# A change to a kernel

A Trainium2 kernel in raw Bass. Each change is traced through the code before it is run; then its result is given, and at the end why.

## The inputs

From the reference program:

~~~python
kernel_name = 'mk_gps_d1_gnn_r8_a14c37'
~~~

The reference program's inputs, by name, type and shape:

~~~text
x: float32 [1250, 768]
src: int32 [40000]
dst: int32 [40000]
L0_gnn_W1: float32 [768, 1024]
L0_gnn_a_src1: float32 [4, 256]
L0_gnn_a_dst1: float32 [4, 256]
L0_gnn_b1: float32 [1024]
L0_gnn_g1: float32 [1024]
L0_gnn_be1: float32 [1024]
L0_gnn_Wr1: float32 [768, 1024]
L0_gnn_br1: float32 [1024]
L0_gnn_W2: float32 [1024, 768]
L0_gnn_a_src2: float32 [1, 768]
L0_gnn_a_dst2: float32 [1, 768]
L0_gnn_b2: float32 [768]
L0_gnn_g2: float32 [768]
L0_gnn_be2: float32 [768]
L0_gnn_Wr2: float32 [1024, 768]
L0_gnn_br2: float32 [768]
L0_mix_W_qkv: float32 [768, 2304]
L0_mix_b_qkv: float32 [2304]
L0_mix_W_out: float32 [768, 768]
L0_mix_b_out: float32 [768]
L0_ffn_gate_w: float32 [768, 4]
L0_ffn_gate_b: float32 [4]
L0_ffn_gate_center: float32 [4]
L0_ffn_w1: float32 [4, 768, 384]
L0_ffn_b1: float32 [4, 384]
L0_ffn_w2: float32 [4, 384, 768]
L0_ffn_b2: float32 [4, 768]
~~~

## The kernel

This version passes the check below. Parts that the changes do not touch are left out, as marked.

~~~python
from contextlib import ExitStack
import concourse.bass as bass
from concourse import mybir
F32 = mybir.dt.float32
BF16 = mybir.dt.bfloat16
U16 = mybir.dt.uint16
I32 = mybir.dt.int32
ALU = mybir.AluOpType
ACT = mybir.ActivationFunctionType
AX_X = mybir.AxisListType.X
NEG = -1.0e30
KB = 256
N, D = 1250, 768
R = 125
T = N // R
KD = D // 128
HEADS, HID = 4, 256
# ... lines 18 to 20 left out
CH = 125
QC = 4
QUADS = EDGES // (CH * QC)
WW = 50
WINDOWS = N // WW
# ... lines 26 to 31 stand in the diff
MIX_EPS = 1e-6
class Shared:
    pass
class Chain:
    def __init__(self, eng, s):
        self.eng, self.sem, self.count = eng, s, 0
    def __call__(self, ins):
        self.count += 1
        ins.then_inc(self.sem, 1)
        self.eng.wait_ge(self.sem, self.count)
def area(m, kb, words, parts=128):
    return m.arena[0:parts, int(kb * KB):int(kb * KB) + words]
def rows_of(v, n=R):
    return v.rearrange("(o n) -> o n", o=1).broadcast_to([n, v.shape[0]])
# ... lines 46 to 49 left out
def moments(dve, link, stats, t, src, mv, done):
# ... lines 51 to 53 left out
    dve.bn_stats(stats[0:R, t % 2, 0:6], src[:, 0:half]).then_inc(link.sem, 1)
# ... lines 55 to 57 left out
def mixer_phase(nc, m, io):
    X = area(m, 0, T * D, R).rearrange("p (t c) -> p t c", t=T)
    QT = area(m, 30, KD * N).rearrange("p (k n) -> p k n", k=KD)
    K = area(m, 60, T * D, R).rearrange("p (t c) -> p t c", t=T)
    V = area(m, 120, T * D, R).rearrange("p (t c) -> p t c", t=T)
    W_SLOT = [area(m, 150 + 9 * i, KD * 384).rearrange("p (k c) -> p k c", k=KD) for i in range(2)]
    XN = [area(m, 168 + 3 * i, D, R) for i in range(2)]
    KVB = area(m, 168, KD * 256).rearrange("p (k a c) -> p k a c", k=KD, a=2)
    BROW = area(m, 174, 2 * D, R)
    BO = area(m, 180, D, R)
    TM = [area(m, 183 + 2 * i, 500) for i in range(2)]
    BD = area(m, 187, 128)
    BQ = area(m, 187.5, KD)
    XNT, ps = m.XNT, m.ps
    x_in, w_in = m.sems("x_in", T), m.sems("w_qkv_in", 2)
    b_in, const_ok = m.sem("b_in"), m.sem("const_ok")
    mv_ok, sd_ok, xn_ok, xt_ok, xnt_ok, xb_ok = (m.sem(s) for s in ("mv_ok", "sd_ok", "xn_ok", "xt_ok", "xnt_ok", "xb_ok"))
    prod_ok, prod_out, min_ok, exp_ok, phi_ok = (m.sem(s) for s in ("prod_ok", "prod_out", "min_ok", "exp_ok", "phi_ok"))
    kv_ok, kvb_ok, y_ok, yt_ok, o_ok, o_out, res_out = (
        m.sem(s) for s in ("kv_ok", "kvb_ok", "y_ok", "yt_ok", "o_ok", "o_out", "res_out"))
    dve_own = m.sem("dve_own1")
    UNITS = ([("q", s, (i, j)) for s in range(2) for i in range(3) for j in range(3)]
# ... lines 80 to 83 left out
    def unit_out(u):
        kind, s, at = UNITS[u]
# ... lines 86 to 89 left out
    with nc.Block() as block:
        @block.sync
        def _(sp):
# ... lines 93 to 96 left out
            sp.dma_start(BROW, rows_of(io.b_qkv[D:3 * D])).then_inc(b_in, 16)
            sp.dma_start(BO, rows_of(io.b_out)).then_inc(b_in, 16)
            with nc.allow_non_contiguous_dma(reason="768 words, once"):
                sp.dma_start(BQ, io.b_qkv[0:D].rearrange("(k p) -> p k", p=128)).then_inc(b_in, 16)
# ... lines 101 to 109 left out
        def _(pool):
            pool.memset(m.ident[:], 0.0).then_inc(const_ok, 1)
            pool.memset(m.ones[:], 1.0).then_inc(const_ok, 1)
# ... lines 113 to 115 left out
            pool.affine_select(out=m.ident[:], in_=m.ident[:], compare_op=ALU.not_equal, fill=1.0, base=0,
                               pattern=[[-1, 128]], channel_multiplier=1).then_inc(const_ok, 1)
# ... lines 118 to 122 left out
            pool.wait_ge(b_in, 48)
            for t in range(T):
                pool.wait_ge(xn_ok, t + 1)
                pool.tensor_tensor(X[:, t, :], X[:, t, :], BO, ALU.add).then_inc(xb_ok, 1)
# ... lines 127 to 134 left out
        def _(act):
            def copy_xt(t):
                for j in range(2):
                    act.wait_ge(xt_ok, 2 * t + j + 1)
# ... lines 139 to 141 left out
            for t in range(T):
                act.wait_ge(mv_ok, t + 1)
                act.activation(m.sd[0:R, t:t + 1], m.mv[0:R, t, 1:2], ACT.Sqrt, bias=m.eps[0:R, :]).then_inc(sd_ok, 1)
# ... lines 145 to 153 left out
        def _(dve):
            link = Chain(dve, dve_own)
            def normalise(t):
                dve.wait_ge(sd_ok, t + 1)
                link(dve.reciprocal(m.rstd[0:R, t:t + 1], m.sd[0:R, t:t + 1]))
                if t >= 2:
                    dve.wait_ge(xt_ok, 2 * (t - 1))
                dve.tensor_scalar(XN[t % 2], X[:, t, :], m.mv[0:R, t, 0:1], m.rstd[0:R, t:t + 1],
                                  ALU.subtract, ALU.mult).then_inc(xn_ok, 1)
# ... lines 163 to 168 left out
            dve.wait_ge(b_in, 48)
            def finish_phi(u):
# ... lines 171 to 173 left out
                dve.scalar_tensor_tensor(out=z, in0=z, scalar=0.0, in1=tm, op0=ALU.max, op1=ALU.add).then_inc(phi_ok, 1)
# ... lines 175 to 198 left out
            for u in range(2 * T):
                s, t = divmod(u, T)
                dve.wait_ge(o_ok, u + 1)
                part = X[:, t, 384 * s:384 * s + 384]
                dve.tensor_tensor(part, ps[0:R, 4 + u % 4, 0:384], part, ALU.add).then_inc(o_out, 1)
        @block.tensor
        def _(pe):
            pe.wait_ge(const_ok, 7)
            for t in range(T):
                pe.wait_ge(xn_ok, t + 1)
                for j in range(2):
                    if t >= 2:
                        pe.wait_ge(xnt_ok, 2 * (t - 2) + j + 1)
                    for k in range(3):
                        tr = pe.transpose(ps[:, 2 * (t % 2) + j, R * k:R * k + R],
# ... lines 214 to 216 left out
            for u, (kind, s, at) in enumerate(UNITS):
# ... lines 218 to 222 left out
                for k in range(KD):
# ... lines 224 to 228 left out
                    mm = pe.matmul(ps[0:p, u % 4, 0:w], a, b, start=k == 0, stop=k == KD - 1)
# ... lines 230 to 232 left out
            for j in range(KD):
# ... lines 234 to 238 left out
                for t in range(T):
                    mm = pe.matmul(ps[:, 4 + j % 2, 128:256], K[:, t, c], m.ones[0:R, :], start=t == 0, stop=t == T - 1)
# ... lines 241 to 249 left out
            for u in range(2 * T):
# ... lines 251 to 254 left out
                for k in range(KD):
                    mm = pe.matmul(ps[0:R, 4 + u % 4, 0:384], QT[:, k, R * t:R * t + R], W_SLOT[s][:, k, :],
                                   start=k == 0, stop=k == KD - 1)
                mm.then_inc(o_ok, 1)
class Graph:
# ... lines 260 to 286 left out
        self.hot_ok, self.hot_free, self.count_ok, self.c_ok, self.cb_ok, self.mask_ps, self.mask_ok = (
            m.sem(s) for s in ("hot_ok", "hot_free", "count_ok", "c_ok", "cb_ok", "gmask_ps", "gmask_ok"))
# ... lines 289 to 301 left out
    def pool_constants(self, pool):
        ok = self.const_ok
        pool.iota(self.WSTART, [[WW, WINDOWS]], base=0, channel_multiplier=0, allow_small_or_imprecise_dtypes=True).then_inc(ok, 1)
        pool.iota(self.QIDX, [[1, 2]], base=0, channel_multiplier=1, allow_small_or_imprecise_dtypes=True).then_inc(ok, 1)
# ... lines 306 to 309 left out
        pool.affine_select(out=self.DIAG, in_=self.DIAG, compare_op=ALU.not_equal, fill=1.0, base=-self.SHIFT,
                           pattern=[[1, self.DIAG.shape[1]]], channel_multiplier=-T).then_inc(ok, 1)
        pool.tensor_copy(self.IDB, self.m.ident[0:R, 0:R]).then_inc(ok, 1)
    def dve_keys(self, dve, link):
        EF, EA, EK, KEYS, LOHI, ps = self.EF, self.EA, self.EK, self.KEYS, self.LOHI, self.m.ps
# ... lines 315 to 342 left out
        link(dve.scalar_tensor_tensor(out=LOHI[:, 1:2], in0=LOHI[:, 0:1], scalar=1.0, in1=LOHI[:, 1:2],
                                      op0=ALU.add, op1=ALU.max))
# ... lines 345 to 358 left out
    def dve_window(self, dve, w):
        first, end = self.bounds_of(dve, w)
        with dve.Fori(first, end) as q:
            dve.reg_add(self.dve_quad, self.dve_quad, 1)
            dve.wait_ge(self.hot_free, self.dve_quad)
            off = dve.snap(self.dve_slot, min_val=0, max_val=512 * (RING - 1))
# ... lines 365 to 370 left out
    def pe_keys(self, pe):
        ps, ident, KEYS = self.m.ps, self.m.ident, self.KEYS
# ... lines 373 to 376 left out
    def pe_edges(self, pe):
        ps, ident = self.m.ps, self.m.ident
        for a in range(2):
            pe.wait_ge(self.ek_ok, a + 1)
            for k in range(QC):
                tr = pe.transpose(ps[0:CH, 2 + a, QUADS * k:QUADS * (k + 1)], self.EK[:, a, CH * k:CH * (k + 1)],
# ... lines 383 to 392 left out
    def pe_window(self, pe, w):
# ... lines 394 to 404 left out
        with pe.Fori(first, end) as q:
            off = pe.snap(self.pe_slot, min_val=0, max_val=512 * (RING - 1))
            for k in range(QC):
                pe.reg_add(self.pe_chunk, self.pe_chunk, 1)
                pe.wait_ge(self.hot_ok, self.pe_chunk)
                mm = pe.matmul(out, self.b_slot(off, k), self.key_slot(off, k), start=False, stop=False)
# ... lines 411 to 414 left out
    def pe_turn(self, pe, pair):
        pe.wait_ge(self.cb_ok, self.PER * (pair + 1))
        for half in range(2):
            for i, (t0, n) in enumerate(self.ROUNDS):
# ... lines 419 to 421 left out
                for t in range(n):
                    mm = pe.matmul(self.m.ps[0:R, 6 + at % 2, R * t:R * t + R],
# ... lines 424 to 441 left out
class Attention:
    def __init__(self, m, name, heads, width, XL, kb):
# ... lines 444 to 451 left out
        sm = area(m, kb + 19.5, 128, R)
# ... lines 453 to 456 left out
        sem = {s: m.sem(f"{name}_{s}") for s in ("score_ok", "dg_ok", "spread_ok", "asb_ok", "max_ok", "lre_ok",
# ... lines 458 to 515 left out
    def act(self, act):
        m = self.m
        def lrelu(g, t):
# ... lines 519 to 522 left out
            act.activation(self.WK[at % 4][:, 0:R * n], m.ps[0:R, 4 + 2 * (g % 2), 0:R * n], ACT.Relu,
                           bias=m.AS8[:, h, t:t + 1], scale=0.8).then_inc(self.lre_ok, 1)
# ... lines 525 to 542 left out
        link(dve.tensor_tensor_reduce(out=self.JUNK, in0=self.ASB, in1=self.m.MT[:, t, :], scale=1.0, scalar=2 * NEG,
                                      op0=ALU.subtract, op1=ALU.max, accum_out=self.MX[:, t:t + 1]))
    def dve_maxima(self, dve, link, h):
        link(dve.tensor_tensor(self.Z, self.MX, self.m.AD[:, h, :], ALU.add))
        link(dve.scalar_tensor_tensor(out=self.M, in0=self.Z, scalar=0.2, in1=self.Z, op0=ALU.mult, op1=ALU.max))
# ... lines 548 to 590 left out
    def pe(self, pe):
# ... lines 592 to 594 left out
        for g in range(self.ngroups):
# ... lines 596 to 599 left out
            for i in range(n):
# ... lines 601 to 603 left out
                for b in range(self.nb):
                    c, w = (0, self.width + 1) if self.nb == 1 else ((0, 384), (384, 385))[b]
                    bank = (tile % 2) * self.nb + b
                    for t in range(T):
                        if i == 0 and b == 0:
                            pe.wait_ge(self.p_ok, T * g + t + 1)
                        mm = pe.matmul(m.ps[0:R, bank, 0:w], self.P[g % 2][:, t, R * i:R * i + R],
# ... lines 611 to 614 left out
def gat1_phase(nc, m, io):
    XL = area(m, 130, HEADS * T * (HID + 1), R).rearrange("p (h t c) -> p h t c", h=HEADS, t=T)
    H = area(m, 90, T * HC, R).rearrange("p (t c) -> p t c", t=T)
    W_SLOT = [area(m, 60 + 6 * i, KD * HID).rearrange("p (k c) -> p k c", k=KD) for i in range(2)]
# ... lines 619 to 621 left out
    XNT, ps = m.XNT, m.ps
# ... lines 623 to 625 left out
    prod_ok, prod_out, r1_out, own = m.sem("prod1_ok"), m.sem("prod1_out"), m.sems("r1_out", 2), m.sem("dve_own3")
    UNITS = [(s, t) for s in range(2 * HEADS) for t in range(T)]
# ... lines 628 to 644 left out
    with nc.Block() as block:
        @block.sync
        def _(sp):
# ... lines 648 to 652 left out
            for i in range(2 * HEADS):
# ... lines 654 to 659 left out
                if i == 0:
                    sp.dma_start(A_ROWS[:, 0:HC], rows_of(io.a_src1.rearrange("h c -> (h c)"))).then_inc(a_in, 16)
                    sp.dma_start(A_ROWS[:, HC:2 * HC], rows_of(io.a_dst1.rearrange("h c -> (h c)"))).then_inc(a_in, 16)
# ... lines 663 to 673 left out
        def _(act):
            def copy_unit(u):
                s, t = UNITS[u]
                act.wait_ge(prod_ok, u + 1)
                if s < HEADS:
                    act.copy(XL[:, s, t, 0:HID], ps[0:R, u % 2, 0:HID]).then_inc(prod_out, 1)
                else:
                    if u >= T * HEADS + 2:
                        act.wait_ge(r1_out[u % 2], 16 * ((u - T * HEADS) // 2))
                    act.copy(ST[u % 2], ps[0:R, u % 2, 0:HID]).then_inc(prod_out, 1)
# ... lines 684 to 695 left out
        def _(dve):
            link = Chain(dve, own)
            def scores(u):
# ... lines 699 to 704 left out
                if t == T - 1:
                    dve.tensor_scalar(m.AS8[:, h, :], m.AS[:, h, :], 0.8, None, ALU.mult)
                    dve.tensor_scalar(m.AS2[:, h, :], m.AS[:, h, :], 0.2, None, ALU.mult).then_inc(att.score_ok, 1)
# ... lines 708 to 719 left out
            dve.wait_ge(graph.mask_ok, 3 * T)
            def finish(tile):
# ... lines 722 to 725 left out
                dve.tensor_scalar(H[:, t, HID * h:HID * (h + 1)], ps[0:R, tile % 2, 0:HID], att.DEN[:, 1:2], None,
                                  ALU.mult).then_inc(att.agg_out, 1)
            att.dve(dve, link, finish)
        @block.tensor
        def _(pe):
            def unit(u):
# ... lines 732 to 735 left out
                for k in range(KD):
                    mm = pe.matmul(ps[0:R, u % 2, 0:HID], XNT[:, k, R * t:R * t + R], W_SLOT[s % 2][:, k, :],
                                   start=k == 0, stop=k == KD - 1)
                mm.then_inc(prod_ok, 1)
            graph.pe_start(pe)
            for kind, i in STEPS:
                if kind == "unit":
                    unit(i)
                elif kind == "keys":
                    graph.pe_keys(pe)
                elif kind == "edges":
                    graph.pe_edges(pe)
                elif kind == "window":
                    graph.pe_window(pe, i)
                elif kind == "turn":
                    graph.pe_turn(pe, i)
                elif kind == "scores":
# ... lines 753 to 757 left out
def gat2_phase(nc, m, io):
    H = area(m, 90, T * HC, R).rearrange("p (t c) -> p t c", t=T)
    H1T = area(m, 130, KH * N).rearrange("p (k n) -> p k n", k=KH)
    ROWS = area(m, 50, 4 * HC, R)
    R1 = [area(m, 66 + 4 * i, HC, R) for i in range(2)]
    WC = 256
    NS = D // WC
    W_SLOT = [area(m, 74 + 8 * i, KH * WC).rearrange("p (k c) -> p k c", k=KH) for i in range(2)]
    ST = [area(m, 201.5 + i, WC, R) for i in range(2)]
    XL = area(m, 171, T * (D + 1), R).rearrange("p (t c) -> p t c", t=T)
# ... lines 768 to 774 stand in the diff
        m.sem(s) for s in ("hb_ok", "rb_ok", "mv1_ok", "sd1_ok", "h1_ok", "ht_ok", "h1t_ok"))
    prod_ok, prod_out, r2_out, own = m.sem("prod2_ok"), m.sem("prod2_out"), m.sems("r2_out", 2), m.sem("dve_own4")
    UNITS = [(s, t) for s in range(2 * NS) for t in range(T)]
    def row(i):
        return ROWS[:, HC * i:HC * (i + 1)]
    with nc.Block() as block:
        @block.sync
        def _(sp):
            for i, v in enumerate((io.b1, io.g1, io.be1, io.br1)):
                sp.dma_start(row(i), rows_of(v)).then_inc(row_in, 16)
            for i in range(2):
                sp.dma_start(W_SLOT[i], slab_of(io.W2, WC * i, WC)).then_inc(w_in[i], 16)
            for t in range(T):
# ... lines 788 to 793 stand in the diff
            def store_r2(i):
                for u in range(T * i, T * (i + 1)):
                    sp.wait_ge(prod_out, T * NS + u + 1)
                    sp.dma_start(m.r2_d[u % T * R:(u % T + 1) * R, WC * i:WC * (i + 1)], ST[u % 2]).then_inc(r2_out[u % 2], 16)
            for i in range(2, 2 * NS):
                if i - 2 >= NS:
                    store_r2(i - 2 - NS)
                sp.wait_ge(prod_ok, T * (i - 1))
                w = io.W2 if i < NS else io.Wr2
# ... lines 803 to 812 stand in the diff
                pool.tensor_tensor(H[:, t, :], H[:, t, :], row(0), ALU.add).then_inc(hb_ok, 1)
                pool.wait_ge(r1_in[t % 2], 16 * (t // 2 + 1))
                pool.tensor_tensor(R1[t % 2], R1[t % 2], row(3), ALU.add).then_inc(rb_ok, 1)
            pool.wait_ge(ht_ok, 2 * T)
            att.pool(pool)
        @block.scalar
        def _(act):
            def copy_h1(t):
                for j in range(2):
                    act.wait_ge(ht_ok, 2 * t + j + 1)
                    act.copy(H1T[:, 4 * j:4 * j + 4, R * t:R * t + R],
                             ps[:, 2 + 2 * (t % 2) + j, 0:4 * R].rearrange("p (k n) -> p k n", k=4)).then_inc(h1t_ok, 1)
            def deviation(t):
                act.wait_ge(mv_ok, t + 1)
                act.activation(m.sd[0:R, t:t + 1], m.mv[0:R, t, 1:2], ACT.Sqrt, bias=m.eps[0:R, :]).then_inc(sd_ok, 1)
            def projections():
                for u, (s, t) in enumerate(UNITS):
# ... lines 830 to 841 left out
                    if s < NS:
                        act.copy(XL[:, t, WC * s:WC * (s + 1)], ps[0:R, u % 2, 0:WC]).then_inc(prod_out, 1)
                    else:
                        if u >= T * NS + 2:
                            act.wait_ge(r2_out[u % 2], 16 * ((u - T * NS) // 2))
                        act.copy(ST[u % 2], ps[0:R, u % 2, 0:WC]).then_inc(prod_out, 1)
# ... lines 848 to 850 left out
        def _(dve):
            link = Chain(dve, own)
            dve.wait_ge(row_in, 64)
            def rest(t):
# ... lines 855 to 861 left out
                dve.scalar_tensor_tensor(out=h, in0=h, scalar=0.0, in1=R1[t % 2], op0=ALU.max, op1=ALU.add).then_inc(h1_ok, 1)
# ... lines 863 to 869 left out
            for t in range(T):
                dve.wait_ge(prod_out, T * (NS - 1) + t + 1)
                for i, col in ((0, m.AS), (1, m.AD)):
                    link(dve.tensor_tensor_reduce(out=TJ, in0=XL[:, t, 0:D], in1=A_ROWS[:, D * i:D * (i + 1)], scale=1.0,
                                                  scalar=0.0, op0=ALU.mult, op1=ALU.add, accum_out=col[:, 0, t:t + 1]))
            dve.tensor_scalar(m.AS8[:, 0, :], m.AS[:, 0, :], 0.8, None, ALU.mult)
            dve.tensor_scalar(m.AS2[:, 0, :], m.AS[:, 0, :], 0.2, None, ALU.mult).then_inc(att.score_ok, 1)
            def finish(t):
                b = 2 * (t % 2)
                dve.wait_ge(att.agg_ok, t + 1)
                link(dve.tensor_scalar(att.DEN[:, 0:1], ps[0:R, b + 1, 384:385], 1e-16, None, ALU.add))
                link(dve.reciprocal(att.DEN[:, 1:2], att.DEN[:, 0:1]))
                dve.tensor_scalar(H2[:, t, :].rearrange("p (j c) -> p j c", j=2), ps[0:R, b:b + 2, 0:384], att.DEN[:, 1:2],
                                  None, ALU.mult).then_inc(att.agg_out, 1)
            att.dve(dve, link, finish)
        @block.tensor
        def _(pe):
            def turn_h1(t):
                pe.wait_ge(h1_ok, t + 1)
                for j in range(2):
                    if t >= 2:
                        pe.wait_ge(h1t_ok, 2 * (t - 2) + j + 1)
                    for k in range(4):
                        tr = pe.transpose(ps[:, 2 + 2 * (t % 2) + j, R * k:R * k + R],
                                          H[:, t, (4 * j + k) * 128:(4 * j + k + 1) * 128], m.ident[0:R, 0:R])
                    tr.then_inc(ht_ok, 1)
            for u, (s, t) in enumerate(UNITS):
# ... lines 897 to 907 left out
                for k in range(KH):
                    mm = pe.matmul(ps[0:R, u % 2, 0:WC], H1T[:, k, R * t:R * t + R], W_SLOT[s % 2][:, k, :],
                                   start=k == 0, stop=k == KH - 1)
                mm.then_inc(prod_ok, 1)
            pe.wait_ge(prod_out, len(UNITS))
            pe.wait_ge(ones_ok, 1)
# ... lines 914 to 947 stand in the diff
        @block.sync
# ... lines 949 to 979 stand in the diff
                pool.tensor_tensor(H2[:, t, :], H2[:, t, :], row(0), ALU.add).then_inc(hb_ok, 1)
                pool.wait_ge(p_in[t % 2], 32 * (t // 2 + 1))
# ... lines 982 to 1018 stand in the diff
                link(dve.reciprocal(m.rstd[0:R, t:t + 1], m.sd[0:R, t:t + 1]))
                link(dve.tensor_scalar(h, h, m.mv[0:R, t, 0:1], m.rstd[0:R, t:t + 1], ALU.subtract, ALU.mult))
                link(dve.tensor_tensor(h, h, row(1), ALU.mult))
                dve.wait_ge(rr_ok, 2 * t + 3)
                dve.tensor_tensor(X1[:, t, :], h, R2[t % 2], ALU.add).then_inc(x1_ok, 1)
                dve.wait_ge(x1_ok, t + 1)
                moments(dve, link, m.wstats, t, X1[:, t, :], m.mw, mw_ok)
# ... lines 1026 to 1034 stand in the diff
                    dve.wait_ge(hb_ok, t + 1)
                    moments(dve, link, m.stats, t, H2[:, t, :], m.mv, mv_ok)
                if 1 <= t <= T:
# ... lines 1038 to 1071 stand in the diff
                    if t >= 2:
# ... lines 1073 to 1119 stand in the diff
        def sem(name):
            return ctx.enter_context(nc.semaphore(name))
        def sb(name, shape):
            return ctx.enter_context(nc.sbuf_tensor(name, shape, F32))
        m = Shared()
        m.nc = nc
        m.sem, m.sems = sem, lambda name, n: [sem(f"{name}{i}") for i in range(n)]
        m.arena = sb("arena", [128, 205 * KB])
        m.ident, m.ones, m.eps = sb("ident", [128, 128]), sb("ones", [128, 128]), sb("eps", [128, 1])
        m.stats, m.wstats = sb("stats", [128, 2, 12]), sb("wstats", [128, 2, 12])
        m.mv, m.sd, m.rstd = sb("mv", [128, T, 2]), sb("sd", [128, T]), sb("rstd", [128, T])
        m.mw, m.sw, m.rw = sb("mw", [128, T, 2]), sb("sw", [128, T]), sb("rw", [128, T])
        m.AS, m.AD, m.AS2, m.AS8 = (sb(s, [R, HEADS, T]) for s in ("scores_src", "scores_dst", "src_02", "src_08"))
        m.ps = ctx.enter_context(nc.psum_tensor("ps", [128, 8, 512], F32))
        m.XNT = area(m, 90, KD * N).rearrange("p (k n) -> p k n", k=KD)
        m.C = area(m, 0, T * N // 2, R).bitcast(U16).rearrange("p (t n) -> p t n", t=T)
# ... lines 1136 to 1141 stand in the diff
        io.W1, io.a_src1, io.a_dst1 = args["L0_gnn_W1"], args["L0_gnn_a_src1"], args["L0_gnn_a_dst1"]
        io.b1, io.g1, io.be1 = args["L0_gnn_b1"], args["L0_gnn_g1"], args["L0_gnn_be1"]
        io.Wr1, io.br1, io.W2 = args["L0_gnn_Wr1"], args["L0_gnn_br1"], args["L0_gnn_W2"]
        io.a_src2, io.a_dst2, io.b2 = args["L0_gnn_a_src2"], args["L0_gnn_a_dst2"], args["L0_gnn_b2"]
        io.g2, io.be2, io.Wr2 = args["L0_gnn_g2"], args["L0_gnn_be2"], args["L0_gnn_Wr2"]
        io.br2, io.W_qkv, io.b_qkv = args["L0_gnn_br2"], args["L0_mix_W_qkv"], args["L0_mix_b_qkv"]
        io.W_out, io.b_out, io.gate_w = args["L0_mix_W_out"], args["L0_mix_b_out"], args["L0_ffn_gate_w"]
        io.gate_b, io.gate_center, io.w1 = args["L0_ffn_gate_b"], args["L0_ffn_gate_center"], args["L0_ffn_w1"]
        io.fb1, io.w2, io.fb2 = args["L0_ffn_b1"], args["L0_ffn_w2"], args["L0_ffn_b2"]
        io.out = out
# ... lines 1152 to 1155 left out
def kernel(**inputs):
# ... lines 1157 to 1162 left out
    for name in inputs:
        a = _np.ascontiguousarray(inputs[name])
        arrays[f"in_{name}_dram"] = a
        args[name] = nc.dram_tensor(f"in_{name}_dram", a.shape, _mybir.dt.from_np(a.dtype), kind="ExternalInput").ap()
    out = nc.dram_tensor("out_0_dram", (N, D), F32, kind="ExternalOutput").ap()
# ... lines 1168 to 1170 left out
~~~

## The check

Each version is built for the chip and then run in the instruction-level simulator with its race detector on. The run must end, and the outputs must be finite and agree with the reference within bounds. A version can fail by a data race, a semaphore race, a deadlock, NaN or inf, wrong values, a read of memory that it has not written, or a refusal by the build. The simulator fills memory that was never written with NaN and refuses most reads of bytes that still belong to an earlier tile.

## Change 1, to the kernel above

~~~diff
--- before.py
+++ after.py
@@ -26,6 +26,7 @@
 RING = 4
 E_FFN, H_FFN = 4, 384
 KF = H_FFN // 128
+SLOTS = (N + E_FFN * 127) // 128
 SPANS = [(0, 500), (500, 500), (1000, 250)]
 GROUPS = [(0, 4), (4, 3), (7, 3)]
 LN_EPS = 1e-5
@@ -768,7 +769,9 @@
     A_ROWS = area(m, 114, 2 * D, R)
     TJ = area(m, 120, D, R)
     H2 = area(m, 127, T * D, R).rearrange("p (t c) -> p t c", t=T)
+    ZERO = area(m, 203.5, 384)
     ps = m.ps
+    zero_ok, zero_out = m.sem("zero_ok"), m.sem("zero_out")
     att = Attention(m, "gat2", 1, D, lambda h, t: XL[:, t, :], 90)
     row_in, r1_in, w_in, a_in, ones_ok = m.sem("row1_in"), m.sems("r1_in", 2), m.sems("w2_in", 2), m.sem("a2_in"), m.sem("xl2_ones")
     hb_ok, rb_ok, mv_ok, sd_ok, h1_ok, ht_ok, h1t_ok = (
@@ -788,6 +791,9 @@
                 if t >= 2:
                     sp.wait_ge(h1_ok, t - 1)
                 sp.dma_start(R1[t % 2], tile_rows(m.r1_d, t)).then_inc(r1_in[t % 2], 16)
+            sp.wait_ge(zero_ok, 1)
+            sp.dma_start(m.xg_d.rearrange("(p a) (b c) -> p (a b) c", p=128, b=2),
+                         ZERO.unsqueeze(1).broadcast_to([128, 2 * SLOTS, 384])).then_inc(zero_out, 16)
             sp.wait_ge(ht_ok, 2 * T)
             for i, v in enumerate((io.a_src2, io.a_dst2)):
                 sp.dma_start(A_ROWS[:, D * i:D * (i + 1)], rows_of(v.rearrange("h c -> (h c)"))).then_inc(a_in, 16)
@@ -803,10 +809,12 @@
                 sp.dma_start(W_SLOT[i % 2], slab_of(w, WC * (i % NS), WC)).then_inc(w_in[i % 2], 16)
             for i in range(NS - 2, NS):
                 store_r2(i)
+            sp.wait_ge(zero_out, 16)
             for i in range(2):
                 sp.wait_ge(r2_out[i], 16 * T * NS // 2)
         @block.gpsimd
         def _(pool):
+            pool.memset(ZERO, 0.0).then_inc(zero_ok, 1)
             pool.memset(XL[:, :, D:D + 1], 1.0).then_inc(ones_ok, 1)
             pool.wait_ge(row_in, 64)
             for t in range(T):
@@ -914,34 +922,49 @@
             att.pe(pe)
 def ffn_phase(nc, m, io):
     X1 = area(m, 0, T * D, R).rearrange("p (t c) -> p t c", t=T)
-    X2T = area(m, 30, KD * N).rearrange("p (k n) -> p k n", k=KD)
-    W1S = [area(m, 60 + 9 * i, KD * H_FFN).rearrange("p (k c) -> p k c", k=KD) for i in range(2)]
-    XN = [area(m, 78 + 3 * i, D, R) for i in range(2)]
-    MASK = area(m, 78, E_FFN * N).rearrange("p (e n) -> p e n", e=E_FFN)
+    XN = area(m, 30, T * D, R).rearrange("p (t c) -> p t c", t=T)
+    YG = XN
+    W1F = area(m, 60, E_FFN * KD * H_FFN)
+    W2F = area(m, 157, E_FFN * KF * D)
     ROWS = area(m, 98, 4 * D, R)
     R2 = [area(m, 110 + 3 * i, D, R) for i in range(2)]
     RES = [area(m, 116 + 3 * i, D, R) for i in range(2)]
     H2 = area(m, 127, T * D, R).rearrange("p (t c) -> p t c", t=T)
-    HT = area(m, 98, E_FFN * KF * N).rearrange("p (g n) -> p g n", g=E_FFN * KF)
-    W2F = area(m, 157, E_FFN * KF * D).rearrange("p (g c) -> p g c", g=E_FFN * KF)
-    B1C = area(m, 193, E_FFN * KF)
-    GW = area(m, 193.25, KD * E_FFN).rearrange("p (k e) -> p k e", k=KD)
-    GB = area(m, 193.5, 2 * E_FFN, R)
-    SC = area(m, 193.75, T * E_FFN, R).rearrange("p (t e) -> p t e", t=T)
-    OH = area(m, 194, T * E_FFN, R).rearrange("p (t e) -> p t e", t=T)
-    MXS = area(m, 194.25, 2 * T, R)
-    SEL = area(m, 194.5, E_FFN * 128, E_FFN).rearrange("p (e c) -> p e c", e=E_FFN)
-    B2F = area(m, 196.5, D, E_FFN)
-    OHT = area(m, 199.5, N, E_FFN)
+    XG = [area(m, 98 + 3 * i, D) for i in range(2)]
+    XGT = [area(m, 104 + 3 * i, D).rearrange("p (k n) -> p k n", k=KD) for i in range(2)]
+    HS = [area(m, 110 + 1.5 * i, H_FFN) for i in range(2)]
+    HST = [area(m, 113 + 1.5 * i, H_FFN).rearrange("p (k n) -> p k n", k=KF) for i in range(2)]
+    YS = [area(m, 116 + 3 * i, D) for i in range(2)]
+    sm = [area(m, 193 + i / 4, 64) for i in range(16)]
+    SC, OH, CNT, RUN, POS = (x[0:R, 0:T * E_FFN].rearrange("p (t e) -> p t e", t=T) for x in sm[0:5])
+    TOTAL, TILES, START = sm[5][0:R, 0:4], sm[5][0:R, 4:8], sm[5][0:R, 8:12]
+    BEST, TAKEN = sm[6][0:R, 0:T], sm[6][0:R, T:2 * T]
+    STEP = sm[7][0:R, 0:SLOTS]
+    FULL = sm[8][0:R, 0:T * E_FFN].rearrange("p (e k) -> p e k", e=E_FFN)
+    EXP = sm[9][0:R, 0:SLOTS]
+    EOFF = sm[10][0:1, 0:SLOTS].bitcast(I32)
+    POSI = sm[11][0:R, 0:T].bitcast(I32)
+    PIDX = sm[12][0:R, 0:2]
+    GB = sm[13][0:R, 0:2 * E_FFN]
+    SHARE = sm[15][0:E_FFN, 0:SLOTS]
+    TMP = sm[14][0:R, 0:2 * SLOTS].rearrange("p (a j) -> p a j", a=2)
+    TRI = area(m, 197, R, R)
+    GW = area(m, 197.75, KD * E_FFN).rearrange("p (k e) -> p k e", k=KD)
+    SEL = area(m, 122, SLOTS * 128, E_FFN).rearrange("p (j c) -> p j c", j=SLOTS)
+    B1F = area(m, 129, H_FFN, E_FFN)
+    B2F = area(m, 131, D, E_FFN)
+    XT = [area(m, 199 + 3 * i, KD * R).rearrange("p (k n) -> p k n", k=KD) for i in range(2)]
+    WE = KD * H_FFN
     ps = m.ps
-    row_in, p_in, w1_in, w2_in, out_d = m.sem("row2_in"), m.sems("part_in", 2), m.sems("wf1_in", 2), m.sem("wf2_in"), m.sem("out_stored")
+    row_in, gate_in, p_in, w1_in, w2_in, b_in, out_d = (
+        m.sem("row2_in"), m.sem("gate_in"), m.sems("part_in", 2), m.sem("wf1_in"), m.sem("wf2_in"), m.sem("bf_in"), m.sem("out_stored"))
     rr_ok, hb_ok, mv_ok, sd_ok, x1_ok, mw_ok, sw_ok, xn_ok, xt_ok, x2_ok = (
         m.sem(s) for s in ("rr_ok", "hb2_ok", "mv2_ok", "sd2_ok", "x1_ok", "mw_ok", "sw_ok", "xn2_ok", "xt2_ok", "x2_ok"))
-    gate_ok, oh_ok, oht_ps, oht_ok, sel_ok, mask_ps, mask_ok = (
-        m.sem(s) for s in ("gate_ok", "oh_ok", "oht_ps", "oht_ok", "sel_ok", "mask_ps", "mask_ok"))
-    up_ok, gelu_ok, ht_ok, down_ok, out_ok, own = (m.sem(s) for s in ("up_ok", "gelu_ok", "hm_ok", "down_ok", "out_ok", "dve_own5"))
-    G = E_FFN * KF
-    UP = [(g, j) for g in range(G) for j in range(3)]
+    const, gate_one, gate_ok, oh_ok, rank_ok, pos_ok, off_ok, sel_ok = (
+        m.sem(s) for s in ("route_const", "gate_one", "gate_ok", "oh_ok", "rank_ok", "pos_ok", "off_ok", "sel_ok"))
+    sent, xg_in, y_out, yg_in = m.sem("xg_sent"), m.sems("xg_in", 2), m.sems("y_out", 2), m.sems("yg_in", T)
+    gt_ps, gt_ok, up_ok, gelu_ok, hst_ps, hst_ok, down_ok, ys_ok, out_ok, own = (
+        m.sem(s) for s in ("gt_ps", "gt_ok", "up_ok", "gelu_ok", "hst_ps", "hst_ok", "down_ok", "ys_ok", "out_ok", "dve_own5"))
     def row(i):
         return ROWS[:, D * i:D * (i + 1)]
     with nc.Block() as block:
@@ -949,31 +972,41 @@
         def _(sp):
             for i, v in enumerate((io.b2, io.g2, io.be2, io.br2)):
                 sp.dma_start(row(i), rows_of(v)).then_inc(row_in, 16)
-            sp.dma_start(GW, io.gate_w.rearrange("(k p) e -> p k e", p=128)).then_inc(row_in, 16)
-            sp.dma_start(GB[:, 0:E_FFN], rows_of(io.gate_b)).then_inc(row_in, 16)
-            sp.dma_start(GB[:, E_FFN:2 * E_FFN], rows_of(io.gate_center)).then_inc(row_in, 16)
-            sp.dma_start(B2F, io.fb2).then_inc(row_in, 16)
-            with nc.allow_non_contiguous_dma(reason="1536 words, once"):
-                sp.dma_start(B1C, io.fb1.rearrange("e (k p) -> p (e k)", p=128)).then_inc(row_in, 16)
-            for e in range(2):
-                sp.dma_start(W1S[e], io.w1[e].rearrange("(k p) c -> p k c", p=128)).then_inc(w1_in[e], 16)
             for t in range(T):
                 if t >= 2:
                     sp.wait_ge(x1_ok, t - 1)
                 sp.dma_start(R2[t % 2], tile_rows(m.r2_d, t)).then_inc(p_in[t % 2], 16)
                 sp.dma_start(RES[t % 2], tile_rows(m.res_d, t)).then_inc(p_in[t % 2], 16)
-            for e in range(E_FFN):
-                sp.dma_start(W2F[:, KF * e:KF * (e + 1), :], io.w2[e].rearrange("(k p) c -> p k c", p=128)).then_inc(w2_in, 16)
-            for e in range(2, E_FFN):
-                sp.wait_ge(up_ok, 3 * KF * (e - 1))
-                sp.dma_start(W1S[e % 2], io.w1[e].rearrange("(k p) c -> p k c", p=128)).then_inc(w1_in[e % 2], 16)
-            for t in range(T):
-                sp.wait_ge(out_ok, T + t + 1)
+                if t == 1:
+                    sp.dma_start(GW, io.gate_w.rearrange("(k p) e -> p k e", p=128)).then_inc(gate_in, 16)
+                    sp.dma_start(GB[:, 0:E_FFN], rows_of(io.gate_b)).then_inc(gate_in, 16)
+                    sp.dma_start(GB[:, E_FFN:2 * E_FFN], rows_of(io.gate_center)).then_inc(gate_in, 16)
+            sp.wait_ge(x1_ok, T)
+            sp.dma_start(B1F, io.fb1).then_inc(b_in, 16)
+            sp.dma_start(B2F, io.fb2).then_inc(b_in, 16)
+            sp.wait_ge(sent, 16 * T)
+            for j in range(SLOTS + 1):
+                if j < SLOTS:
+                    if j >= 2:
+                        sp.wait_ge(gt_ps, 2 * (j - 1))
+                    sp.dma_start(XG[j % 2], m.xg_d[128 * j:128 * (j + 1), :]).then_inc(xg_in[j % 2], 16)
+                if j >= 1:
+                    i = j - 1
+                    sp.wait_ge(ys_ok, 2 * (i + 1))
+                    sp.dma_start(m.y_d[128 * i:128 * (i + 1), :], YS[i % 2]).then_inc(y_out[i % 2], 16)
+            for i in range(2):
+                sp.wait_ge(y_out[i], 16 * ((SLOTS + 1 - i) // 2))
+            for t in range(T):
+                sp.wait_ge(out_ok, t + 1)
                 sp.dma_start(tile_rows(io.out, t), X1[:, t, :]).then_inc(out_d, 16)
             sp.wait_ge(out_d, 16 * T)
         @block.gpsimd
         def _(pool):
-            pool.wait_ge(row_in, 16 * 9)
+            pool.iota(STEP, [[1, SLOTS]], base=0, channel_multiplier=0, allow_small_or_imprecise_dtypes=True).then_inc(const, 1)
+            pool.iota(PIDX, [[1, 2]], base=0, channel_multiplier=1, allow_small_or_imprecise_dtypes=True).then_inc(const, 1)
+            pool.affine_select(out=TRI, in_=m.ones[0:R, 0:R], compare_op=ALU.is_gt, fill=0.0, base=0,
+                               pattern=[[1, R]], channel_multiplier=-1).then_inc(const, 1)
+            pool.wait_ge(row_in, 16 * 4)
             pool.tensor_tensor(row(3), row(3), row(2), ALU.add).then_inc(rr_ok, 1)
             pool.wait_ge(rr_ok, 1)
             for t in range(T):
@@ -982,37 +1015,51 @@
                 pool.tensor_tensor(R2[t % 2], R2[t % 2], RES[t % 2], ALU.add).then_inc(rr_ok, 1)
                 pool.wait_ge(rr_ok, 2 * t + 2)
                 pool.tensor_tensor(R2[t % 2], R2[t % 2], row(3), ALU.add).then_inc(rr_ok, 1)
+            pool.wait_ge(pos_ok, 1)
+            for t in range(T):
+                pool.indirect_dma_start(m.xg_d, bass.IndirectOffsetOnAxis(ap=POSI[:, t:t + 1], axis=0), XN[:, t, :], None)\
+                    .then_inc(sent, 16)
+            for i in range(2):
+                pool.wait_ge(y_out[i], 16 * ((SLOTS + 1 - i) // 2))
+            for t in range(T):
+                pool.indirect_dma_start(YG[:, t, :], None, m.y_d, bass.IndirectOffsetOnAxis(ap=POSI[:, t:t + 1], axis=0))\
+                    .then_inc(yg_in[t], 16)
         @block.scalar
         def _(act):
             def copy_x2(t):
                 for j in range(2):
                     act.wait_ge(xt_ok, 2 * t + j + 1)
-                    act.copy(X2T[:, 3 * j:3 * j + 3, R * t:R * t + R],
+                    act.copy(XT[t % 2][:, 3 * j:3 * j + 3, :],
                              ps[:, 2 * (t % 2) + j, 0:3 * R].rearrange("p (k n) -> p k n", k=3)).then_inc(x2_ok, 1)
             for t in range(T + 1):
                 if t < T:
                     act.wait_ge(mv_ok, t + 1)
                     act.activation(m.sd[0:R, t:t + 1], m.mv[0:R, t, 1:2], ACT.Sqrt, bias=m.eps[0:R, :]).then_inc(sd_ok, 1)
+                if t < E_FFN:
+                    act.dma_start(W1F[:, WE * t:WE * (t + 1)].rearrange("p (k c) -> p k c", k=KD),
+                                  io.w1[t].rearrange("(k p) c -> p k c", p=128)).then_inc(w1_in, 16)
+                elif t < 2 * E_FFN:
+                    act.dma_start(W2F[:, WE * (t - E_FFN):WE * (t - E_FFN + 1)].rearrange("p (k c) -> p k c", k=KF),
+                                  io.w2[t - E_FFN].rearrange("(k p) c -> p k c", p=128)).then_inc(w2_in, 16)
                 if t >= 1:
                     act.wait_ge(mw_ok, t)
                     act.activation(m.sw[0:R, t - 1:t], m.mw[0:R, t - 1, 1:2], ACT.Sqrt, bias=m.eps[0:R, :]).then_inc(sw_ok, 1)
                 if t >= 2:
                     copy_x2(t - 2)
             copy_x2(T - 1)
-            for i in range(3 * E_FFN):
-                e, (c, w) = i // 3, SPANS[i % 3]
-                act.wait_ge(mask_ps, i + 1)
-                act.copy(MASK[:, e, c:c + w], ps[:, i % 2, 0:w]).then_inc(mask_ok, 1)
-            for u, (g, j) in enumerate(UP):
-                c, w = SPANS[j]
-                act.wait_ge(up_ok, u + 1)
-                act.activation(HT[:, g, c:c + w], ps[:, 2 + u % 2, 0:w], ACT.Gelu, bias=B1C[:, g:g + 1]).then_inc(gelu_ok, 1)
+            for j in range(SLOTS):
+                for i in range(2):
+                    act.wait_ge(gt_ps, 2 * j + i + 1)
+                    act.copy(XGT[j % 2][:, 3 * i:3 * i + 3, :],
+                             ps[:, i, 0:384].rearrange("p (k n) -> p k n", k=3)).then_inc(gt_ok, 1)
+                act.wait_ge(up_ok, j + 1)
+                if j >= 2:
+                    act.wait_ge(hst_ps, j - 1)
+                act.activation(HS[j % 2], ps[:, 3, 0:H_FFN], ACT.Gelu).then_inc(gelu_ok, 1)
         @block.vector
         def _(dve):
             link = Chain(dve, own)
-            dve.wait_ge(row_in, 16 * 9)
-            for e in range(E_FFN):
-                dve.tensor_scalar(SEL[:, e, :], m.ones[0:E_FFN, :], m.ident[0:E_FFN, e:e + 1], None, ALU.mult).then_inc(sel_ok, 1)
+            dve.wait_ge(row_in, 16 * 4)
             def x1_tile(t):
                 h = H2[:, t, :]
                 dve.wait_ge(sd_ok, t + 1)
@@ -1026,9 +1073,7 @@
             def xn_tile(t):
                 dve.wait_ge(sw_ok, t + 1)
                 link(dve.reciprocal(m.rw[0:R, t:t + 1], m.sw[0:R, t:t + 1]))
-                if t >= 2:
-                    dve.wait_ge(xt_ok, 2 * (t - 1))
-                dve.tensor_scalar(XN[t % 2], X1[:, t, :], m.mw[0:R, t, 0:1], m.rw[0:R, t:t + 1], ALU.subtract,
+                dve.tensor_scalar(XN[:, t, :], X1[:, t, :], m.mw[0:R, t, 0:1], m.rw[0:R, t:t + 1], ALU.subtract,
                                   ALU.mult).then_inc(xn_ok, 1)
             for t in range(T + 2):
                 if t < T:
@@ -1038,34 +1083,66 @@
                     x1_tile(t - 1)
                 if t >= 2:
                     xn_tile(t - 2)
+            dve.wait_ge(gate_in, 48)
             link(dve.tensor_tensor(GB[:, 0:E_FFN], GB[:, 0:E_FFN], GB[:, E_FFN:2 * E_FFN], ALU.subtract))
             dve.wait_ge(gate_ok, 1)
             link(dve.tensor_tensor(SC, ps[0:R, 4, 0:T * E_FFN].rearrange("p (t e) -> p t e", t=T),
                                    GB[:, 0:E_FFN].unsqueeze(1).broadcast_to([R, T, E_FFN]), ALU.add))
-            best, taken = MXS[:, 0:T], MXS[:, T:2 * T]
-            link(dve.tensor_reduce(best, SC, AX_X, ALU.max))
-            link(dve.tensor_tensor(SC, SC, best.unsqueeze(2).broadcast_to([R, T, E_FFN]), ALU.is_equal))
-            link(dve.tensor_copy(taken, SC[:, :, 0]))
+            link(dve.tensor_reduce(BEST, SC, AX_X, ALU.max))
+            link(dve.tensor_tensor(SC, SC, BEST.unsqueeze(2).broadcast_to([R, T, E_FFN]), ALU.is_equal))
+            link(dve.tensor_copy(TAKEN, SC[:, :, 0]))
             link(dve.tensor_copy(OH[:, :, 0], SC[:, :, 0]))
             for e in range(1, E_FFN):
-                link(dve.tensor_tensor(OH[:, :, e], taken, SC[:, :, e], ALU.is_lt))
-                link(dve.tensor_tensor(taken, taken, SC[:, :, e], ALU.max))
+                link(dve.tensor_tensor(OH[:, :, e], TAKEN, SC[:, :, e], ALU.is_lt))
+                link(dve.tensor_tensor(TAKEN, TAKEN, SC[:, :, e], ALU.max))
             dve.engine_nop().then_inc(oh_ok, 1)
-            for j, (c, w) in enumerate(SPANS):
-                dve.wait_ge(oht_ps, j + 1)
-                dve.tensor_copy(OHT[:, c:c + w], ps[0:E_FFN, 5 + j, 0:w]).then_inc(oht_ok, 1)
-            dve.wait_ge(mask_ok, 3 * E_FFN)
-            for u, (g, j) in enumerate(UP):
-                c, w = SPANS[j]
-                dve.wait_ge(gelu_ok, u + 1)
-                dve.tensor_tensor(HT[:, g, c:c + w], HT[:, g, c:c + w], MASK[:, g // KF, c:c + w], ALU.mult).then_inc(ht_ok, 1)
-            for u in range(2 * T):
-                s, t = divmod(u, T)
-                part = X1[:, t, 384 * s:384 * s + 384]
-                dve.wait_ge(down_ok, u + 1)
-                dve.tensor_tensor(part, ps[0:R, 4 + u % 4, 0:384], part, ALU.add).then_inc(out_ok, 1)
+            dve.wait_ge(rank_ok, 1)
+            link(dve.tensor_copy(CNT, ps[0:R, 5, 64:64 + T * E_FFN].rearrange("p (t e) -> p t e", t=T)))
+            link(dve.tensor_scalar(RUN[:, 0, :], CNT[:, 0, :], 0.0, None, ALU.mult))
+            for t in range(1, T):
+                link(dve.tensor_tensor(RUN[:, t, :], RUN[:, t - 1, :], CNT[:, t - 1, :], ALU.add))
+            link(dve.tensor_tensor(TOTAL, RUN[:, T - 1, :], CNT[:, T - 1, :], ALU.add))
+            dve.wait_ge(const, 3)
+            link(dve.tensor_scalar(BEST, STEP[:, 0:T], 128.0, None, ALU.mult))
+            link(dve.tensor_tensor(FULL, TOTAL.unsqueeze(2).broadcast_to([R, E_FFN, T]),
+                                   BEST.unsqueeze(1).broadcast_to([R, E_FFN, T]), ALU.is_gt))
+            link(dve.tensor_reduce(TILES, FULL, AX_X, ALU.add))
+            link(dve.tensor_scalar(START[:, 0:1], TILES[:, 0:1], 0.0, None, ALU.mult))
+            for e in range(1, E_FFN):
+                link(dve.tensor_tensor(START[:, e:e + 1], START[:, e - 1:e], TILES[:, e - 1:e], ALU.add))
+            link(dve.tensor_scalar(TAKEN[:, 0:E_FFN], START, 128.0, None, ALU.mult))
+            link(dve.tensor_tensor(RUN, RUN, TAKEN[:, 0:E_FFN].unsqueeze(1).broadcast_to([R, T, E_FFN]), ALU.add))
+            link(dve.tensor_tensor(POS, RUN, ps[0:R, 5, 0:T * E_FFN].rearrange("p (t e) -> p t e", t=T), ALU.add))
+            link(dve.tensor_tensor(POS, POS, OH, ALU.mult))
+            link(dve.tensor_reduce(BEST, POS, AX_X, ALU.add))
+            dve.tensor_copy(POSI, BEST).then_inc(pos_ok, 1)
+            link(dve.tensor_scalar(EXP, STEP, START[:, 1:2], None, ALU.is_ge))
+            for e in range(2, E_FFN):
+                link(dve.tensor_scalar(TMP[:, 0, :], STEP, START[:, e:e + 1], None, ALU.is_ge))
+                link(dve.tensor_tensor(EXP, EXP, TMP[:, 0, :], ALU.add))
+            dve.tensor_scalar(EOFF, EXP[0:1, :], float(WE), None, ALU.mult).then_inc(off_ok, 1)
+            link(dve.tensor_scalar(SHARE, EXP[0:E_FFN, :], PIDX[0:E_FFN, 0:1], None, ALU.is_equal))
+            dve.wait_ge(x1_ok, T)
+            dve.tensor_copy(SEL, SHARE.unsqueeze(2).broadcast_to([E_FFN, SLOTS, 128])).then_inc(sel_ok, 1)
+            for j in range(SLOTS):
+                dve.wait_ge(hst_ps, j + 1)
+                dve.tensor_copy(HST[j % 2], ps[:, 2, 0:H_FFN].rearrange("p (k n) -> p k n", k=KF)).then_inc(hst_ok, 1)
+                for i in range(2):
+                    dve.wait_ge(down_ok, 2 * j + i + 1)
+                    if j >= 2:
+                        dve.wait_ge(y_out[j % 2], 16 * (j // 2))
+                    dve.tensor_copy(YS[j % 2][:, 384 * i:384 * i + 384], ps[:, 4 + 2 * (j % 2) + i, 0:384]).then_inc(ys_ok, 1)
+            for t in range(T):
+                dve.wait_ge(yg_in[t], 16)
+                dve.tensor_tensor(X1[:, t, :], X1[:, t, :], YG[:, t, :], ALU.add).then_inc(out_ok, 1)
         @block.tensor
         def _(pe):
+            def gate(t):
+                pe.wait_ge(x2_ok, 2 * t + 2)
+                for k in range(KD):
+                    mm = pe.matmul(ps[0:R, 4, E_FFN * t:E_FFN * (t + 1)], XT[t % 2][:, k, :], GW[:, k, :],
+                                   start=k == 0, stop=k == KD - 1)
+                return mm
             for t in range(T):
                 pe.wait_ge(xn_ok, t + 1)
                 for j in range(2):
@@ -1073,47 +1150,62 @@
                         pe.wait_ge(x2_ok, 2 * (t - 2) + j + 1)
                     for k in range(3):
                         tr = pe.transpose(ps[:, 2 * (t % 2) + j, R * k:R * k + R],
-                                          XN[t % 2][:, (3 * j + k) * 128:(3 * j + k + 1) * 128], m.ident[0:R, 0:R])
+                                          XN[:, t, (3 * j + k) * 128:(3 * j + k + 1) * 128], m.ident[0:R, 0:R])
                     tr.then_inc(xt_ok, 1)
-            pe.wait_ge(row_in, 16 * 9)
-            for t in range(T):
-                pe.wait_ge(x2_ok, 2 * t + 2)
-                for k in range(KD):
-                    mm = pe.matmul(ps[0:R, 4, E_FFN * t:E_FFN * (t + 1)], X2T[:, k, R * t:R * t + R], GW[:, k, :],
-                                   start=k == 0, stop=k == KD - 1)
-            mm.then_inc(gate_ok, 1)
+                if t == 0:
+                    pe.wait_ge(gate_in, 48)
+                else:
+                    gate(t - 1).then_inc(gate_one, 1)
+            gate(T - 1).then_inc(gate_ok, 1)
             pe.wait_ge(oh_ok, 1)
-            for j, (c, w) in enumerate(SPANS):
-                for i in range(w // R):
-                    tr = pe.transpose(ps[0:E_FFN, 5 + j, R * i:R * i + R], OH[:, c // R + i, :], m.ident[0:R, 0:R])
-                tr.then_inc(oht_ps, 1)
-            pe.wait_ge(oht_ok, 3)
-            pe.wait_ge(sel_ok, E_FFN)
-            for i in range(3 * E_FFN):
-                e, (c, w) = i // 3, SPANS[i % 3]
-                if i >= 2:
-                    pe.wait_ge(mask_ok, i - 1)
-                pe.matmul(ps[:, i % 2, 0:w], SEL[:, e, :], OHT[:, c:c + w], start=True, stop=True).then_inc(mask_ps, 1)
-            for u, (g, j) in enumerate(UP):
-                e, f, (c, w) = g // KF, g % KF, SPANS[j]
-                pe.wait_ge(w1_in[e % 2], 16 * (e // 2 + 1))
-                if u >= 2:
-                    pe.wait_ge(gelu_ok, u - 1)
-                for k in range(KD):
-                    mm = pe.matmul(ps[:, 2 + u % 2, 0:w], W1S[e % 2][:, k, 128 * f:128 * f + 128], X2T[:, k, c:c + w],
-                                   start=k == 0, stop=k == KD - 1)
-                mm.then_inc(up_ok, 1)
-            pe.wait_ge(ht_ok, len(UP))
+            pe.wait_ge(const, 3)
+            pe.matmul(ps[0:R, 5, 0:T * E_FFN], TRI, OH.rearrange("p t e -> p (t e)"), start=True, stop=True)
+            pe.matmul(ps[0:R, 5, 64:64 + T * E_FFN], m.ones[0:R, 0:R], OH.rearrange("p t e -> p (t e)"), start=True, stop=True)\
+              .then_inc(rank_ok, 1)
+            pe.wait_ge(off_ok, 1)
+            pe.wait_ge(sel_ok, 1)
+            pe.wait_ge(b_in, 32)
+            pe.wait_ge(w1_in, 16 * E_FFN)
             pe.wait_ge(w2_in, 16 * E_FFN)
-            for u in range(2 * T):
-                s, t = divmod(u, T)
-                if u >= 4:
-                    pe.wait_ge(out_ok, u - 3)
-                for g in range(G):
-                    pe.matmul(ps[0:R, 4 + u % 4, 0:384], HT[:, g, R * t:R * t + R], W2F[:, g, 384 * s:384 * s + 384],
-                              start=g == 0, stop=False)
-                pe.matmul(ps[0:R, 4 + u % 4, 0:384], OHT[:, R * t:R * t + R], B2F[:, 384 * s:384 * s + 384],
-                          start=False, stop=True).then_inc(down_ok, 1)
+            off = None
+            for j in range(SLOTS + 1):
+                before = off
+                if j < SLOTS:
+                    off = pe.value_load(EOFF[0:1, j:j + 1], min_val=0, max_val=(E_FFN - 1) * WE)
+                    pe.wait_ge(xg_in[j % 2], 16 * (j // 2 + 1))
+                    for i in range(2):
+                        if j >= 1:
+                            pe.wait_ge(gt_ok, 2 * (j - 1) + i + 1)
+                        for k in range(3):
+                            tr = pe.transpose(ps[:, i, 128 * k:128 * (k + 1)], XG[j % 2][:, (3 * i + k) * 128:(3 * i + k + 1) * 128],
+                                              m.ident[:])
+                        tr.then_inc(gt_ps, 1)
+                if j >= 1:
+                    i = j - 1
+                    pe.wait_ge(gelu_ok, i + 1)
+                    if i >= 1:
+                        pe.wait_ge(hst_ok, i)
+                    for k in range(KF):
+                        tr = pe.transpose(ps[:, 2, 128 * k:128 * (k + 1)], HS[i % 2][:, 128 * k:128 * (k + 1)], m.ident[:])
+                    tr.then_inc(hst_ps, 1)
+                if j < SLOTS:
+                    pe.wait_ge(gt_ok, 2 * (j + 1))
+                    for k in range(KD):
+                        pe.matmul(ps[:, 3, 0:H_FFN], XGT[j % 2][:, k, :], W1F[:, H_FFN * k:H_FFN * (k + 1) + (E_FFN - 1) * WE][:, bass.ds(off, H_FFN)],
+                                  start=k == 0, stop=False)
+                    pe.matmul(ps[:, 3, 0:H_FFN], SEL[:, j, :], B1F, start=False, stop=True).then_inc(up_ok, 1)
+                if j >= 1:
+                    i = j - 1
+                    pe.wait_ge(hst_ok, i + 1)
+                    for h in range(2):
+                        out = ps[:, 4 + 2 * (i % 2) + h, 0:384]
+                        if i >= 2:
+                            pe.wait_ge(ys_ok, 2 * (i - 2) + h + 1)
+                        for k in range(KF):
+                            c = D * k + 384 * h
+                            pe.matmul(out, HST[i % 2][:, k, :], W2F[:, c:c + 384 + (E_FFN - 1) * WE][:, bass.ds(before, 384)],
+                                      start=k == 0, stop=False)
+                        pe.matmul(out, SEL[:, i, :], B2F[:, 384 * h:384 * h + 384], start=False, stop=True).then_inc(down_ok, 1)
 def gps_block(nc, args, out):
     ctx = ExitStack()
     with ctx:
@@ -1136,6 +1228,8 @@
         m.MT = area(m, 24.5, T * N // 2, R).bitcast(BF16).rearrange("p (t n) -> p t n", t=T)
         m.res_d = nc.dram_tensor("res_scratch", (N, D), F32, kind="Internal").ap()
         m.r1_d = nc.dram_tensor("r1_scratch", (N, HC), F32, kind="Internal").ap()
+        m.xg_d = nc.dram_tensor("xg_scratch", (128 * SLOTS, D), F32, kind="Internal").ap()
+        m.y_d = nc.dram_tensor("y_scratch", (128 * SLOTS, D), F32, kind="Internal").ap()
         m.r2_d = nc.dram_tensor("r2_scratch", (N, D), F32, kind="Internal").ap()
         io = Shared()
         io.x, io.src, io.dst = args["x"], args["src"], args["dst"]
~~~

### Trace

1. Hunks in order.
- Constants: `SLOTS = (1250 + 508) // 128 = 13`.
- gat2: `ZERO` at 203.5, semaphores `zero_ok` and `zero_out`, a zero fill of `xg_d`, one Pool memset.
- ffn layout: `XN` holds all ten tiles at 30, whole `W1F` and `W2F`, per-slot buffers over `ROWS`/`R2`/`RES`, small tiles from 193, new semaphores.
- ffn sync, Pool, scalar, vector, tensor: routing by count, scatter to `xg_d`, 13 slots of expert work in banks 0–7, rows to `y_d`, gather into `YG`.
- Two DRAM scratch tensors of 1664 × 768.

2. Are 13 slots enough? The sum of ceil(n_e/128) is at most floor((1250 + 4·127)/128) = 13. `FULL` compares TOTAL with 0, 128, …, 1152, so one expert may have up to 10 tiles, and 1250 needs exactly 10.

3. Zero fill. `ZERO` spans 203.5 to 205. `ST` spans 201.5 to 203.5, and `XL` ends at 171 + 7690/256 = 201.04. The arena ends at 205 exactly: 203.5·256 + 384 = 52480 = 205·256 words. The destination view is [128, 26, 384], as is the broadcast source. `sp.wait_ge(zero_ok, 1)` follows Pool's memset, and `sp.wait_ge(zero_out, 16)` closes the transfer inside the gat2 block. Every row of `xg_d` is written before ffn scatters, so padding rows are finite.

4. ffn space, in units of 256 words.
- X1 0–30, XN 30–60, W1F 60–96, ROWS 98–110, R2 110–116, RES 116–122, H2 127–157, W2F 157–193, small tiles 193–197.
- TRI ends at 197.49, GW at 197.85, XT at 201.93 and 204.93. In bytes XT[1] ends at (51712 + 750)·4 = 209848, below 209920.
- XG/XGT cover ROWS, HS/HST cover R2, YS covers RES. SEL 122–128.5, B1F 129–130.5 and B2F 131–134 cover H2.

5. Do late buffers land on live ones? B1F and B2F follow `sp.wait_ge(x1_ok, T)`, after the last read of H2. SEL follows the same wait on Vector. XG loads follow `sp.wait_ge(sent, 16 * T)`; the scatters follow `pos_ok`, which Vector raises after all x1 tiles and Pool's adds. XGT, HS, HST and YS hang off those loads through gt_ps, up_ok, hst_ps and down_ok. All covered.

6. XT double buffer: `gate_one` is incremented and never awaited, so what protects XT[0] when tile 2 overwrites it? Scalar's copy of tile 2 waits `xt_ok` 5, raised by a transpose issued after gate(0). The Trainium skill's TensorE page says matmuls start and complete in program order, and a transpose is a matmul there. That protects tile 2, a middle tile 5 (gate(3) precedes its transposes), and tile 9 likewise.

7. First phase deadlock? PE at t=1 waits x2_ok 2, from Scalar's third trip, which needs mv_ok 3 and mw_ok 2. Vector's third trip gives both before xn_tile(0), and sw_ok 1 came on Scalar's second trip. PE's transposes of tile 0 then release the copy. `gate_in` is issued at sync's t=1, before any wait. Vector's removed xt_ok wait is not needed, since XN has a place per tile.

8. Routing arithmetic. TRI keeps ones where i − p > 0, so TRI.T @ OH counts earlier rows of the tile. The ones product gives totals on all rows. Both use bank 5, columns 0–39 and 64–103, each with start; the PSUM page says start clears bits, not data, and neither group accumulates further. RUN is an exclusive sum over tiles, START an exclusive sum over TILES, POS = RUN + 128·START + rank, masked by OH. `POSI` receives exact integers, distinct per token. Each dependent Vector step is a `link`, so reads see finished writes; CNT and POS take one PSUM input.

9. EXP counts starts not above j for experts 1 to 3, so empty experts and spare slots give 0 to 3. EOFF is at most 3·2304. SHARE compares EXP with PIDX, which equals p, after `dve.wait_ge(const, 3)`. SEL then holds ones in row e, so its product with B1F or B2F adds that expert's bias.

10. Scatter and gather. Could ten scatters write one row? Indices are unique across tiles, so no row repeats; `sent` is awaited at its full total of 160. How the detector sizes an indirect destination is not printed and is left aside. XN is finished before `pos_ok` by xn_ok, PE, gate_ok, Vector. The gather overwrites XN after y_out reaches 112 and 96 (7 even slots, 6 odd), which follows `sent` through sync. Each gather has its own `yg_in[t]`.

11. Slot pipeline, first trips. PE j=0: value_load after off_ok, XG[0] transposed into banks 0 and 1, gt_ok 2, up into bank 3. PE j=1: XG[1] after gt_ok 1 and 2, gelu_ok 1, hst in bank 2, up for slot 1 after gelu freed bank 3, down for slot 0 in banks 4 and 5. Vector's bank 4 and 5 routing reads precede off_ok. Sync j=2 waits gt_ps 2 for XG[0]; slot 0's store was released by ys_ok 2.

12. Middle j=6: XG[0] reload waits gt_ps 10, five slots done. XGT[0] was freed by up_ok 5, HS[0] by `hst_ps` 5. HST[0] was freed by down_ok 10, awaited earlier by Vector. YS[0] waits y_out[0] at 48, three stores. Banks 4–7 wait on ys_ok of two slots back. Last j=13 does only slot 12, and sync waits ys_ok 26, the total. Does a shared DMA semaphore overlap itself? xg_in[0] and y_out[0] take a new transfer only after the previous one was awaited, as the DMA page requires.

13. Dynamic slices. W1F window: k=5 runs 1920 to 9216, offset at most 6912 plus 384 fits the 7296-word window. W2F: c at most 1920, ending at 9216. The code behind `b_slot(off, k)`, which already takes a register offset, is left out. `w1_in` and `w2_in` are awaited at 64, the full total. How many registers 13 `value_load`s hold is not printed.

14. Result: `X1 + YG` equals the old masked sum with the same biases, and Gelu sees the bias already in PSUM. The call drops its bias argument; ScalarE applies scale and bias, with the default unseen.

15. No fault was met. The riskiest new access is the unguarded-looking XT reuse, closed by `act.wait_ge(xt_ok, 2 * t + j + 1)` with PE's program order; next is the gather into XN, closed by `pool.wait_ge(y_out[i], 16 * ((SLOTS + 1 - i) // 2))`. Leftover doubt lies in the detector's handling of scatters and in registers. The forecast is a pass.

Verdict before the run: it passes the check (chance of passing: 77 in 100).

### Result

The version passed the check.

## Why change 1 passed

A near version failed with a semaphore race:

~~~text
SemaphoreRace: DVE (I-13733) waits for semaphore $236 yg_in >= 16, which can be met by Pool (I-13083) (incremented it to 16) and also by Pool (I-13110) (incremented it to 160): on hardware the wait may pass after either.
~~~

From that version to this one:

~~~diff
--- before.py
+++ after.py
@@ -963,5 +963,5 @@
     const, gate_one, gate_ok, oh_ok, rank_ok, pos_ok, off_ok, sel_ok = (
         m.sem(s) for s in ("route_const", "gate_one", "gate_ok", "oh_ok", "rank_ok", "pos_ok", "off_ok", "sel_ok"))
-    sent, xg_in, y_out, yg_in = m.sem("xg_sent"), m.sems("xg_in", 2), m.sems("y_out", 2), m.sem("yg_in")
+    sent, xg_in, y_out, yg_in = m.sem("xg_sent"), m.sems("xg_in", 2), m.sems("y_out", 2), m.sems("yg_in", T)
     gt_ps, gt_ok, up_ok, gelu_ok, hst_ps, hst_ok, down_ok, ys_ok, out_ok, own = (
         m.sem(s) for s in ("gt_ps", "gt_ok", "up_ok", "gelu_ok", "hst_ps", "hst_ok", "down_ok", "ys_ok", "out_ok", "dve_own5"))
@@ -1024,5 +1024,5 @@
             for t in range(T):
                 pool.indirect_dma_start(YG[:, t, :], None, m.y_d, bass.IndirectOffsetOnAxis(ap=POSI[:, t:t + 1], axis=0))\
-                    .then_inc(yg_in, 16)
+                    .then_inc(yg_in[t], 16)
         @block.scalar
         def _(act):
@@ -1134,5 +1134,5 @@
                     dve.tensor_copy(YS[j % 2][:, 384 * i:384 * i + 384], ps[:, 4 + 2 * (j % 2) + i, 0:384]).then_inc(ys_ok, 1)
             for t in range(T):
-                dve.wait_ge(yg_in, 16 * (t + 1))
+                dve.wait_ge(yg_in[t], 16)
                 dve.tensor_tensor(X1[:, t, :], X1[:, t, :], YG[:, t, :], ALU.add).then_inc(out_ok, 1)
         @block.tensor
~~~

The place most easily broken is the return path. Pool issues ten gathers with no wait between them:

`pool.indirect_dma_start(YG[:, t, :], None, m.y_d, ...)`

Vector consumes them one tile at a time. What keeps this right is one semaphore per gather: `m.sems("yg_in", T)`, `.then_inc(yg_in[t], 16)` and `dve.wait_ge(yg_in[t], 16)`. Each semaphore then has a single incrementer, and 16 is its full total.

The near version had one `yg_in` and the wait `dve.wait_ge(yg_in, 16 * (t + 1))`. Its message names the wait at 16, which is the t = 0 trip. It says Pool I-13083 can meet that wait by raising the count to 16, and Pool I-13110 by raising it to 160. The 160 is ten gathers of 16, so I-13110 is likely the last gather.

The rule comes from the message and from the Trainium skill's DMA page. Transfers in flight together finish independently on up to 16 engines, so increments of later gathers can fill an earlier count, and where a wait counts only some of them, one semaphore is needed per in-flight slot.

`sent` is also shared by ten transfers, but it is awaited only at `16 * T` = 160, its full total. `xg_in` and `y_out` take a new transfer on each semaphore only after the previous one has been awaited.

On a chip. No chip run of this version is shown, and a pass in the simulator leaves that open.

The trace in hindsight. The forecast was right. Step 10 holds the deciding fact, "Each gather has its own `yg_in[t]`", but gives it in passing without saying what a shared count would do. Step 12 asks that question only of `xg_in` and `y_out`, and step 15 ranks XT reuse and the XN overwrite as riskiest instead.

One figure is off, without effect: step 4's "GW 197.85" recounts to 197.75 + 24/256 = 197.84. The 13 slots, 209848 bytes, 112 and 96, gt_ps 10 and the 7296-word window all recount as written.

The pass settles the doubts left open in steps 10, 13 and 14, for the simulator and build only: indirect scatters, registers for 13 `value_load` calls, and Gelu's default bias. Step 13's mention of `b_slot` rests on a left-out body.

To carry over. When a change issues several DMAs without waits between them and consumes them one by one, check that each has its own semaphore; a shared one is sound only where each increment that a wait does not count is ordered after that wait or after the increments it counted, as when the wait is for the full total.
